# A change to a kernel

A Trainium2 kernel in raw Bass. Each change is traced through the code before it is run; then its result is given, and at the end why.

## The inputs

From the reference program:

~~~python
kernel_name = 'mk_xattn_ffn_d2_seqx_r8_12bbb5'
~~~

The reference program's inputs, by name, type and shape:

~~~text
x: float32 [4, 512, 128]
ctx_1024: float32 [4, 32, 128]
L0_xattn_ln_m_g: float32 [128]
L0_xattn_ln_m_b: float32 [128]
L0_xattn_ln_l_g: float32 [128]
L0_xattn_ln_l_b: float32 [128]
L0_xattn_Wq: float32 [128, 1024]
L0_xattn_Wkv: float32 [128, 2048]
L0_xattn_Wout: float32 [1024, 128]
L0_ffn_router_w: float32 [128, 8]
L0_ffn_router_b: float32 [8]
L0_ffn_w1: float32 [8, 128, 1024]
L0_ffn_w2: float32 [8, 512, 128]
L1_xattn_w_q: float32 [128, 128]
L1_xattn_w_kv: float32 [128, 16]
L1_xattn_w_concat: float32 [128, 128]
L1_ffn_Wr: float32 [128, 8]
L1_ffn_Wg: float32 [8, 128, 256]
L1_ffn_Wu: float32 [8, 128, 256]
L1_ffn_Wd: float32 [8, 256, 128]
~~~

## The kernel

This version passes the check below. Parts that the changes do not touch are left out, as marked.

~~~python
from contextlib import ExitStack
import concourse.bass as bass
from concourse import mybir
F32 = mybir.dt.float32
F32R = mybir.dt.float32r
I32 = mybir.dt.int32
U32 = mybir.dt.uint32
ALU = mybir.AluOpType
ACT = mybir.ActivationFunctionType
AX = mybir.AxisListType
P = 128
BANK = 512
EPS = 1e-5
class Steps:
    def __init__(self, sem, names):
        self.sem, self.names = sem, names
    def at(self, run, name):
        return self.sem, run * len(self.names) + self.names.index(name) + 1
def rounds(background, order, steps, lanes):
    for _ in range(steps):
        for job in background[:lanes]:
            try:
                name = next(job)
            except StopIteration:
                background.remove(job)
                continue
            if name is not None:
                order.append(name)
def build(nc, x, ctx, lnm_g, lnm_b, lnl_g, lnl_b, Wq, Wkv, Wout, rw, rb, w1, w2, cq, ckv, cc, Wr, Wg, Wu, Wd, out):
    B, S, D = x.shape
    M = ctx.shape[1]
    INNER = Wq.shape[1]
    DH = 64
    H = INNER // DH
    E = rw.shape[1]
    F_B = w2.shape[1]
    F_D = Wd.shape[1]
    HC = 16
    DC = D // HC
    TPB = S // P
    NT = B * TPB
    KT = S // P
    TOPS_OF = TPB + 1
    PAIRS = H // 2
    N = B * S
    ROW = D + 2
    TILES_B = (N - E) // P + E
    TILES_D = (2 * N - E) // P + E
    KNOWN = [B - 1, 2]
    EARLY = [-(-(KNOWN[0] * S - E * (P - 1)) // P), -(-(2 * KNOWN[1] * S - E * (P - 1)) // P) - 1]
    LAG = (1, 2)
    GROUP = 4
    OTS = GROUP + 2
    ALL = B * PAIRS
    assert D == P and B * M == P and S == BANK and HC * M == BANK
    with ExitStack() as stack:
        def sb(name, *shape, dt=F32):
            return stack.enter_context(nc.sbuf_tensor(name, [P, *shape], dt))
        def sem(name):
            return stack.enter_context(nc.semaphore(name))
        X = sb("X", NT, D)
        NRM = sb("NRM", TPB, ROW)
        WC = sb("WC", 4, D)
        WKREP = WC[:, 3, :]
        CTX, CTXN, CT = (WC[:, i, :] for i in range(3))
        STATS = sb("STATS", B, TPB, 6)
        MV = sb("MV", B, TPB, 2)
        RSTD = sb("RSTD", B, TPB)
        NMR = sb("NMR", B, TPB)
        MINUS_HALF = sb("MINUS_HALF", TPB)
        IDENT = sb("IDENT", P)
        ONES = sb("ONES", P)
        GAINS = sb("GAINS", 4)
        GROWS = WC[0:4, 3, :]
        XT = sb("XT", S)
        CTH = sb("CTH", P, dt=F32R)
        CTL = sb("CTL", P, dt=F32R)
        CTRAW = sb("CTRAW", P)
        WOUT = sb("WOUT", PAIRS, D)
        KCH = sb("KCH", PAIRS, P, dt=F32R)
        KCF = sb("KCF", PAIRS, P)
        TOPS = sb("TOPS", TPB, 2, 2)
        TOPT = sb("TOPT", P + 16 * TPB)
        MINUS = sb("MINUS", P, dt=F32R)
        with ExitStack() as queries:
            QF = queries.enter_context(nc.sbuf_tensor("QF", [P, GROUP, S], F32))
            TOPROW = queries.enter_context(nc.sbuf_tensor("TOPROW", [P, GROUP, S], F32R))
        BIG = sb("BIG", 3, KT * INNER)
        V = BIG[:, 1:3, :].rearrange("p k (t n) -> p k t n", t=KT)
        VC = sb("VC", B, PAIRS // GROUP, P)
        PT = sb("PT", 4, KT, S)
        PTT = PT[:, :, :, :].rearrange("p a k n -> p (a k n)").rearrange("p (r t h n) -> p r t h n", r=2, t=KT, h=2)
        PTC = sb("PTC", 2, 2, S)
        WA = PT[:, 0:2, :, :].rearrange("p a k n -> p (a k n)")[:, 0:3 * INNER]
        PSUMS = sb("PSUMS", 2, 2, S)
        ROWS_F = sb("ROWS_F", GROUP + 1, 32)
        REC = sb("REC", S)
        RECS = sb("RECS", S, dt=F32R)
        SPREAD_F = PT[:, 2, 0, :].rearrange("p (a n) -> p a n", a=GROUP)
        MINUS_F = PT[:, 2, 1, 0:P]
        SPREAD = sb("SPREAD", GROUP, P, dt=F32R)
        OT = sb("OT", OTS, S)
        RW = sb("RW", 2, E)
        RB = sb("RB", E)
        RBT = RB[:, :].unsqueeze(1).broadcast_to([P, TPB, E])
        TIE = sb("TIE", TPB, E)
        ROUT = sb("ROUT", 2, 6, TPB, E)
        RSM = sb("RSM", 2, 8, TPB)
        FILL = sb("FILL", TPB)
        PLACE = sb("PLACE", 2, 3, TPB, E)
        SLOT = sb("SLOT", 2, 2, TPB, dt=I32)
        RUN = sb("RUN", 2, NT + 1, E)
        LOWER = sb("LOWER", P)
        JP = sb("JP", TILES_D)
        TOKEN = sb("TOKEN", NT)
        EMPTY = sb("EMPTY", ROW)
        LIN = sb("LIN", E * NT)
        INCL = sb("INCL", E, E)
        TAB = sb("TAB", 4, E)
        ROW_OF = sb("ROW_OF", TILES_D, dt=I32)
        DONE = sb("DONE", E)
        NEXT = sb("NEXT", E)
        LINB = sb("LINB", TILES_D)
        W_OF = sb("W_OF", TILES_D, dt=I32)
        IDX = sb("IDX", 8, dt=I32)
        DUMP = sb("DUMP", TILES_D)
        KREP = PT[:, 1, 0, 0:P]
        VREP = sb("VREP", B, DC)
        with ExitStack() as first:
            def sb1(name, *shape):
                return first.enter_context(nc.sbuf_tensor(name, [P, *shape], F32R))
            WH = sb1("WH", 3, INNER)
            WL = sb1("WL", 3, INNER)
            XTH = sb1("XTH", 2, S)
            XTL = sb1("XTL", 2, S)
            QH = sb1("QH", 2, S)
            QL = sb1("QL", 2, S)
            KH = sb1("KH", 2, S)
            KL = sb1("KL", 2, S)
        W2ALL = sb("W2ALL", E * F_B)
        SIL = sb("SIL", 3, BANK)
        XGT = sb("XGT", 3, P)
        XG = sb("XG", 8, ROW)
        PASSED = sb("PASSED", TILES_D, E)
        SHIFT = sb("SHIFT", TILES_D, E)
        HAS = sb("HAS", E, NT)
        TAB8 = sb("TAB8", E, E)
        LINROW = sb("LINROW", 2, TILES_D)
        WS = sb("WS", 2, 2, BANK)
        YS = sb("YS", 8, P)
        CMASK = sb("CMASK", HC)
        CMASK4 = sb("CMASK4", 4)
        CTREP = PT[:, 0, 2, :].rearrange("p (b c k) -> p b c k", b=B, c=4)
        C_BUFS = PTC[:, :, :, :].rearrange("p a b n -> p (a b n)")
        KBD = C_BUFS[:, 0:B * P].rearrange("p (b h k) -> p b h k", b=B, h=4)
        TOPC = C_BUFS[:, BANK:2 * BANK].rearrange("p (t c n) -> p t c n", t=TPB, c=4)
        TOPROWC = C_BUFS[:, 2 * BANK:3 * BANK]
        MINUSC = C_BUFS[:, 3 * BANK:3 * BANK + P]
        VBD = C_BUFS[:, 3 * BANK + P:3 * BANK + P + B * 32].rearrange("p (b n) -> p b n", b=B)
        SUMBD = C_BUFS[:, 3 * BANK + P + B * 32:3 * BANK + P + (B + 1) * 32]
        PSUM = stack.enter_context(nc.psum_tensor("PSUM", [P, 8, BANK], F32))
        W1G, W1U = BIG[:, 0, :], BIG[:, 1, :]
        WGUALL = BIG[:, 0, :]
        WDALL = BIG[:, 1, 0:E * 2 * F_D]
        INTS = [PSUMS[:, 0, i, 0:E * NT].bitcast(I32) for i in range(2)]
        TOKEN_INTS = PSUMS[:, 0, 0, E * NT:E * NT + NT].bitcast(I32)
        NORMS = [BIG[:, 2, i * TPB * ROW:(i + 1) * TPB * ROW] for i in range(2 * B - 1)]
        NORM = [NORMS[b].rearrange("p (t n) -> p t n", t=TPB) for b in range(B)]
        NORM2 = [NORMS[B + b].rearrange("p (t n) -> p t n", t=TPB) for b in range(B - 1)] + [NRM[:, :, :]]
        FEAT = [OT[:, b, :] for b in range(B)]
        QT = [NORMS[b][:, 0:S] for b in range(B)]
        OC = PSUMS[:, :, 0, :]
        def dram(name, rows, width):
            return nc.dram_tensor(name, [rows, width], F32, kind="Internal").ap()
        LIST = [dram("lists_b", E * N + TILES_B * P, ROW), dram("lists_d", E * N + TILES_D * P, ROW)]
        RES = [dram("results_b", N + TILES_B * P, D), dram("results_d", 2 * N + TILES_D * P, D)]
# ... lines 177 to 183 left out
        cleared = [sem("cleared_b"), sem("cleared_d")]
        s_sent = [[sem(f"rows_{w}{i}") for i in "01"] for w in "bd"]
        s_x = [sem(f"list_tile_{i}") for i in range(8)]
# ... lines 187 to 189 left out
        CONST = Steps(sem("consts"), ["ident0", "ident", "half", "ones", "empty0", "empty", "topt", "minus0", "rows0", "spread0",
                                      "minus1", "minus2", "rows1", "rows", "rows_c0", "rows_c1", "rows_c", "iota0", "iota2", "iota1",
                                      "spread1", "spread", "tie", "lower", "incl0", "incl", "run", "next"])
        s_lin = sem("lin")
        s_jp = sem("jp")
# ... lines 195 to 198 left out
        RUN_OF = {name: i for i, name in enumerate(runs)}
        LN = Steps(sem("ln"), ["stats", "aggr"])
        LNP = Steps(sem("ln_pool"), ["eps", "less", "rstd", "bias"])
        s_nrm = sem("normed")
        LNB = [Steps(sem(f"ln_{b}"), ["stats", "aggr"]) for b in range(B)]
        LNBP = [Steps(sem(f"ln_pool_{b}"), ["eps", "less", "rstd", "bias"]) for b in range(B)]
# ... lines 205 to 209 left out
        TURN_OF = {name: i + 1 for i, name in enumerate(turns)}
        s_tr = sem("lane_turned")
        CTD = Steps(sem("ctx_dve"), ["ct", "low", "raw"])
        s_cth = sem("ctx_high")
        XTD = Steps(sem("features_dve"), ["feat", "low"])
# ... lines 215 to 240 left out
        s_copied, s_index = sem("row_copies"), sem("row_numbers")
        TABLES = Steps(sem("tables"), ["has", "used", "mul", "shift", "incl", "incl2", "passed", "moved", "row", "row_of",
                                       "exp", "w_of"])
        EARLY_TABLES = Steps(sem("early_tables"), ["has", "used", "mul", "shift", "incl", "incl2", "passed", "moved", "row",
                                                   "row_of", "exp", "w_of", "done", "next", "base"])
        s_dump = sem("dump_rows")
        s_tx, s_xt, s_fill, s_idx = sem("list_turned"), sem("list_kept"), sem("fill"), sem("row_index")
        s_ws = sem("expert_weights_kept")
        s_gu, s_sil, s_hid = sem("gate_up"), sem("silu"), sem("hidden")
        s_dn, s_ysc = sem("down"), sem("scaled")
        CMASKS = Steps(sem("masks"), ["one", "from", "head", "topc", "minus0", "minus1", "minus2", "minus3", "minus4"])
        CD = Steps(sem("kv_dve"), ["wk", "ctrep", "krep", "vrep", "mask4"])
        CP = Steps(sem("kv_pe"), ["k", "v"])
        s_kb, s_vb = sem("kb"), sem("vb")
        s_taken = [sem("taken_b"), sem("taken_d")]
        CPP = [Steps(sem(f"c_pe{b}"), ["turn", "q", "top", "topturn", "scores", "sums", "pv", "made"]) for b in range(B)]
        CPA = [Steps(sem(f"c_act{b}"), ["feat", "q", "toprow", "exp0", "exp1"]) for b in range(B)]
        CPD = [Steps(sem(f"c_dve{b}"), ["top0", "top1", "rec", "normed"]) for b in range(B)]
        s_cadd = sem("c_added")
        TAKES_BANKS = {"values", "context_values", "qk", "top", "max_turn", "scores", "context_scores", "context_sums", "spread", "out", "a_turn", "r0_turn", "r0_logits", "r0_run"}
        ITERATION = (
# ... lines 262 to 264 left out
        def put(i, at, name, a):
            beside[i].setdefault(at, []).append((name, a))
# ... lines 267 to 322 left out
        last = 2 * B - 1
        for at in ITERATION:
# ... lines 325 to 353 left out
        SCORED = {step: i + 1 for i, step in enumerate(scored)}
        def scores_of(i):
            return SCORED["scores", (i, KT - 1)]
        def context_of(g):
            return SCORED["context_scores", g]
# ... lines 359 to 366 left out
        def rows_done(which, b):
            return s_sent[which][b % 2], 16 * TPB * (which + 1) * (b // 2 + 1)
        def over_e(v):
            return v.unsqueeze(2).broadcast_to([P, TPB, E])
        def stage(which):
            FF, tiles = (F_B, TILES_B) if which == 0 else (F_D, TILES_D)
            return FF, tiles, 0 if which == 0 else TILES_B
        def tile_banks(which, j):
            if which == 0:
                return (3 if j == 1 else 7, (2, 0)[j % 2], (6, 5)[j % 2]) if j < EARLY[0] else (6 + j % 2, (2, 0)[j % 2], 4 + j % 2)
            return (6, 5)[j] if j < 2 else (7, 5)[j % 2], j % 3, (6, 4)[j % 2]
        def fetched(g):
            return s_x[g % 8], 16 * (g // 8 + 1)
        def scattered(g):
            return s_y[g % 8], 16 * (g // 8 + 1)
        def sync_program(sp):
# ... lines 383 to 394 left out
            sp.dma_start(RB[:, :], rb.rearrange("(a e) -> a e", a=1).broadcast_to([P, E])).then_inc(ld_r, 16)
            sp.wait_ge(*CONST.at(0, "empty"))
            for which in range(2):
                view = LIST[which].rearrange("(p n) w -> p n w", p=P)
                n = LIST[which].shape[0] // P
                for i in range(4):
                    a, z = i * n // 4, (i + 1) * n // 4
                    sp.dma_start(view[:, a:z, :], EMPTY[:, :].unsqueeze(1).broadcast_to([P, z - a, ROW])).then_inc(cleared[which], 16)
            sp.wait_ge(*CTD.at(0, "raw"))
            sp.wait_ge(s_vctx, 1)
# ... lines 405 to 407 left out
            sp.wait_ge(s_pv, (B - 1) * PAIRS)
# ... lines 409 to 414 left out
            def gates_of(first, end):
                sp.dma_start(W1G.rearrange("p (e n) -> p e n", e=E)[:, first:end, :],
                             w1[first:end, :, 0:F_B].rearrange("e p n -> p e n")).then_inc(ld_w1, 16)
# ... lines 418 to 421 left out
            for which in range(2):
# ... lines 423 to 426 left out
                for j in range(n_tiles):
# ... lines 428 to 431 left out
                    if before + j >= 8:
                        sp.wait_ge(s_ysc, before + j - 7)
                    at = sp.value_load(ROW_OF[0:1, j:j + 1], min_val=0, max_val=E * N + (n_tiles - 1) * P)
                    sp.dma_start(XG[:, (before + j) % 8, :], LIST[which][bass.ds(at, P), :]).then_inc(s_x[(before + j) % 8], 16)
                for g in range(before + n_tiles - 8, before + n_tiles):
                    sp.wait_ge(*scattered(g))
                sp.wait_ge(s_kb, B)
                sp.wait_ge(s_vb, B + 1)
# ... lines 440 to 446 left out
                if which == 0:
                    sp.wait_ge(s_dn, TILES_B)
                    for i, w in enumerate((Wg, Wu)):
                        sp.dma_start(WGUALL.rearrange("p (e a n) -> p a e n", e=E, a=2)[:, i],
# ... lines 451 to 458 left out
        def pool_program(pool):
            pool.memset(IDENT[:, :], 0.0).then_inc(CONST.sem, 1)
            pool.wait_ge(*CONST.at(0, "ident0"))
            pool.affine_select(out=IDENT[:, :], in_=IDENT[:, :], compare_op=ALU.not_equal, fill=1.0, base=0,
                               pattern=[[-1, P]], channel_multiplier=1).then_inc(CONST.sem, 1)
            pool.memset(MINUS_HALF[:, :], -0.5).then_inc(CONST.sem, 1)
            pool.memset(ONES[:, :], 1.0).then_inc(CONST.sem, 1)
            pool.memset(EMPTY[:, :], 0.0).then_inc(CONST.sem, 1)
            pool.wait_ge(*CONST.at(0, "empty0"))
            pool.memset(EMPTY[:, D:D + 1], -1.0).then_inc(CONST.sem, 1)
            pool.wait_ge(*CONST.at(0, "half"))
            def constants():
                pool.memset(TOPT[:, :], 0.0).then_inc(CONST.sem, 1)
                pool.memset(MINUS_F, 0.0).then_inc(CONST.sem, 1)
                pool.memset(ROWS_F[:, :, :], 1.0).then_inc(CONST.sem, 1)
                pool.memset(SPREAD_F, 0.0).then_inc(CONST.sem, 1)
                for k in range(2):
                    pool.wait_ge(*CONST.at(0, f"minus{k}"))
                    pool.affine_select(out=MINUS_F, in_=MINUS_F, compare_op=ALU.not_equal, fill=-1.0, base=-64 * k,
                                       pattern=[[0, P]], channel_multiplier=1).then_inc(CONST.sem, 1)
                pool.wait_ge(*CONST.at(0, "rows0"))
                pool.memset(ROWS_F[:, 0:GROUP, 0:GROUP], 0.0).then_inc(CONST.sem, 1)
                pool.wait_ge(*CONST.at(0, "rows1"))
                for p in range(GROUP):
                    last = pool.memset(ROWS_F[:, p, p:p + 1], 1.0)
                last.then_inc(CONST.sem, 1)
                pool.memset(ROWS_F[:, GROUP, 0:GROUP], 1.0).then_inc(CONST.sem, 1)
                pool.wait_ge(*CONST.at(0, "rows_c0"))
                pool.affine_select(out=ROWS_F[:, GROUP, 0:GROUP], in_=ROWS_F[:, GROUP, 0:GROUP], compare_op=ALU.is_ge, fill=0.0,
                                   base=0, pattern=[[-M, GROUP]], channel_multiplier=1).then_inc(CONST.sem, 1)
                pool.wait_ge(*CONST.at(0, "rows_c1"))
                pool.affine_select(out=ROWS_F[:, GROUP, 0:GROUP], in_=ROWS_F[:, GROUP, 0:GROUP], compare_op=ALU.is_ge, fill=0.0,
                                   base=M - 1, pattern=[[M, GROUP]], channel_multiplier=-1).then_inc(CONST.sem, 1)
                pool.iota(INTS[0][:, 0:TILES_D], [[P, TILES_D]], base=0, channel_multiplier=1).then_inc(CONST.sem, 1)
                pool.iota(TOKEN_INTS, [[S, B], [1, TPB]], base=0, channel_multiplier=TPB).then_inc(CONST.sem, 1)
                pool.iota(INTS[1][:, :], [[P, E * NT]], base=0, channel_multiplier=0).then_inc(CONST.sem, 1)
                for k in range(2):
                    pool.wait_ge(*CONST.at(0, f"spread{k}"))
                    for p in range(GROUP):
                        for half in range(2):
                            part = SPREAD_F[:, p, 64 * half:64 * half + 64]
                            last = pool.affine_select(out=part, in_=part, compare_op=ALU.not_equal, fill=1.0,
                                                      base=-(64 * k + 32 * half + p), pattern=[[0, 64]], channel_multiplier=1)
                    last.then_inc(CONST.sem, 1)
                for i in range(E):
                    last = pool.memset(TIE[:, :, i:i + 1], float(E - i))
                last.then_inc(CONST.sem, 1)
                pool.wait_ge(*CONST.at(0, "ones"))
                pool.affine_select(out=LOWER[:, :], in_=ONES[:, :], compare_op=ALU.is_gt, fill=0.0, base=0, pattern=[[1, P]],
                                   channel_multiplier=-1).then_inc(CONST.sem, 1)
                pool.memset(INCL[:, :, :], 1.0).then_inc(CONST.sem, 1)
                pool.wait_ge(*CONST.at(0, "incl0"))
                pool.affine_select(out=INCL[:, :, :], in_=INCL[:, :, :], compare_op=ALU.is_ge, fill=0.0, base=0,
                                   pattern=[[1, E], [-1, E]], channel_multiplier=0).then_inc(CONST.sem, 1)
                for which in range(2):
                    for i in range(E):
                        last = pool.memset(RUN[:, which, 0, i:i + 1], float(i * N))
                last.then_inc(CONST.sem, 1)
                pool.memset(NEXT[:, E - 1:E], float(N)).then_inc(CONST.sem, 1)
            def scale_and_bias(lane, made, normed, run, j, n, twice=False):
                pool.wait_ge(*lane.at(run, "aggr"))
                if run:
                    pool.wait_ge(normed, run)
                if twice:
                    pool.tensor_scalar(RSTD[:, j, 0:n], MV[:, j, 0:n, 1], 1.0 + EPS, EPS * EPS, ALU.mult, ALU.add).then_inc(made.sem, 1)
                else:
                    pool.tensor_scalar(RSTD[:, j, 0:n], MV[:, j, 0:n, 1], EPS, None, ALU.add).then_inc(made.sem, 1)
                pool.tensor_scalar(NMR[:, j, 0:n], MV[:, j, 0:n, 0], -1.0, None, ALU.mult).then_inc(made.sem, 1)
                pool.wait_ge(*made.at(run, "eps"))
                pool.tensor_tensor(RSTD[:, j, 0:n], RSTD[:, j, 0:n], MINUS_HALF[:, 0:n], ALU.pow).then_inc(made.sem, 1)
                pool.wait_ge(*made.at(run, "rstd"))
                pool.tensor_tensor(NMR[:, j, 0:n], NMR[:, j, 0:n], RSTD[:, j, 0:n], ALU.mult).then_inc(made.sem, 1)
            def send(which, b, rows, parts):
                for k, t in parts:
                    pool.indirect_dma_start(
                        LIST[which], bass.IndirectOffsetOnAxis(ap=SLOT[:, b % 2, k, t:t + 1].bitcast(U32), axis=0),
                        rows[k][:, t, :], None).then_inc(s_sent[which][b % 2], 16)
            def scatter(which, j):
                g = stage(which)[2] + j
                pool.wait_ge(s_idx, g + 1)
                pool.wait_ge(s_ysc, g + 1)
                pool.indirect_dma_start(
                    RES[which], bass.IndirectOffsetOnAxis(ap=IDX[:, g % 8:g % 8 + 1].bitcast(U32), axis=0),
                    YS[:, g % 8, :], None).then_inc(s_y[g % 8], 16)
            scale_and_bias(LN, LNP, s_nrm, RUN_OF["ctx"], 1, 1)
            scale_and_bias(LN, LNP, s_nrm, RUN_OF["a", 0], 0, TPB, twice=True)
            constants()
            for name, a, place, banks in order_a:
# ... lines 547 to 550 left out
                elif name == "r0_send":
                    pool.wait_ge(cleared[0], 64)
# ... lines 553 to 585 left out
                elif name == "kv_spread":
                    pool.wait_ge(*CD.at(0, "mask4"))
                    for b in range(B):
                        pool.tensor_tensor(KBD[:, b, :, :], CMASK4[:, :].unsqueeze(2).broadcast_to([P, 4, M]),
                                           KREP[:, b * M:(b + 1) * M].unsqueeze(1).broadcast_to([P, 4, M]), ALU.mult).then_inc(s_kb, 1)
                        pool.tensor_tensor(VBD[:, b, :].rearrange("p (h d) -> p h d", h=4),
                                           ROWS_F[:, GROUP, 0:4].unsqueeze(2).broadcast_to([P, 4, DC]),
                                           VREP[:, b, :].unsqueeze(1).broadcast_to([P, 4, DC]), ALU.mult).then_inc(s_vb, 1)
                elif name == "ev":
                    scatter(0, a)
            for j in range(EARLY[0], TILES_B):
                scatter(0, j)
            for name, a in order_c:
                if name == "c_scale":
                    scale_and_bias(LNB[a], LNBP[a], s_nrmb[a], 0, a, TPB)
                elif name == "r_scale":
                    scale_and_bias(LNB[a], LNBP[a], s_nrmb[a], 1, a, TPB)
                    pool.wait_ge(*CPP[a].at(0, "scores"))
                    pool.tensor_scalar(NORM[a][:, :, D], TOKEN[:, a * TPB:(a + 1) * TPB], 0.0, None, ALU.add).then_inc(s_index, 1)
                    pool.tensor_scalar(NORM2[a][:, :, D], TOKEN[:, a * TPB:(a + 1) * TPB], float(N), None, ALU.add).then_inc(s_index, 1)
                elif name == "r_front":
                    pool.wait_ge(cleared[1], 64)
                    pool.wait_ge(s_copied, a + 1)
                    pool.wait_ge(s_index, 2 * (a + 1))
                    pool.wait_ge(*RD1[a].at(0, "slot"))
                    send(1, a, [NORM[a], NORM2[a]], [(0, t) for t in range(TPB)])
# ... lines 612 to 616 left out
            def normalise(run, j, src, dst, n, made=LNP, normed=s_nrm):
                act.wait_ge(*made.at(run, "bias"))
                for t in range(n):
                    last = act.activation(dst(t), src(t), ACT.Identity, scale=RSTD[:, j, t:t + 1], bias=NMR[:, j, t:t + 1])
                last.then_inc(normed, 1)
            def x_of(b):
                return lambda t: X[:, b * TPB + t, :]
            def nrm(t):
                return NRM[:, t, 0:D]
            normalise(RUN_OF["ctx"], 1, lambda t: CTX, lambda t: CTXN, 1)
            def round_weights(w, ld):
                act.wait_ge(ld, 16)
                act.activation(WH[:, w, :], WA[:, w * INNER:(w + 1) * INNER], ACT.Copy).then_inc(s_wh, 1)
            def round_context_keys(part):
                act.wait_ge(s_kc, part + 1)
                act.activation(KCH[:, part * GROUP:(part + 1) * GROUP, :].rearrange("p n m -> p (n m)"), PSUM[:, 7 - part, :],
                               ACT.Copy).then_inc(s_kch, 1)
            def keep_weights(which, j):
                FF, n_tiles, before = stage(which)
                g = before + j
                if j in (0, EARLY[which]):
                    act.wait_ge(*(TABLES if j else EARLY_TABLES).at(which, "w_of"))
                if j == 0:
                    act.wait_ge(*((ld_w1, 48) if which == 0 else (ld_d1, 32)))
                if g >= 2:
                    act.wait_ge(s_gu, g - 1)
                n = 2 * FF // BANK
                at = act.value_load(W_OF[0:1, j:j + 1], min_val=0, max_val=(E - 1) * BANK)
                act.activation(WS[:, g % 2, 0:n, :], BIG[:, 0:n, bass.ds(at, BANK)], ACT.Copy).then_inc(s_ws, 1)
            def silu(which, j):
                FF, n_tiles, before = stage(which)
                g = before + j
                act.wait_ge(s_gu, g + 1)
                if g >= 3:
                    act.wait_ge(s_dn, g - 2)
                act.activation(SIL[:, g % 3, 0:FF], PSUM[:, tile_banks(which, j)[1], 0:FF], ACT.Silu).then_inc(s_sil, 1)
            def experts(which, first):
                n_tiles = stage(which)[1]
                keep_weights(which, first)
                keep_weights(which, first + 1)
                for j in range(first, n_tiles):
                    silu(which, j)
                    if j + 2 < n_tiles:
                        keep_weights(which, j + 2)
# ... lines 661 to 665 left out
            def split_features(b):
                k = b % 2
                act.wait_ge(*XTD.at(b, "feat"))
                if b >= 2:
                    act.wait_ge(s_qk, (b - 1) * PAIRS)
                    act.wait_ge(s_vp, (b - 1) * KT)
                act.activation(XTH[:, k, :], XT[:, :], ACT.Copy).then_inc(s_xth, 1)
# ... lines 673 to 795 left out
        def vector_program(dve):
            def x_of(b):
                return lambda t: X[:, b * TPB + t, :]
            def features(b, bank):
                dve.wait_ge(s_tr, TURN_OF["a", b])
                dve.wait_ge(s_gk, 1)
                if b > 0:
                    dve.wait_ge(s_xth, b)
                    dve.wait_ge(*XTD.at(b - 1, "low"))
                if b > 2:
                    dve.wait_ge(*RP0.at(b - 3, "logits"))
                dve.tensor_scalar(XT[:, :], PSUM[:, bank, :], GAINS[:, 0:1], GAINS[:, 1:2], ALU.mult, ALU.add).then_inc(XTD.sem, 1)
            def split_features(b):
                k = b % 2
                dve.wait_ge(s_xth, b + 1)
                dve.wait_ge(*XTD.at(b, "feat"))
                dve.tensor_tensor(XTL[:, k, :], XT[:, :], XTH[:, k, :].bitcast(F32), ALU.subtract).then_inc(XTD.sem, 1)
            def mean_and_variance(run, j, src, n, lane=LN, normed=s_nrm):
                if run:
                    dve.wait_ge(normed, run)
                for t in range(n):
                    last = dve.bn_stats(STATS[:, j, t, :], src(t))
                last.then_inc(lane.sem, 1)
                dve.wait_ge(*lane.at(run, "stats"))
                for t in range(n):
                    last = dve.bn_aggr(MV[:, j, t, :], STATS[:, j, t, :])
                last.then_inc(lane.sem, 1)
# ... lines 823 to 828 left out
            def rest_of_weights(w, nth):
                dve.wait_ge(s_wh, nth)
                dve.tensor_tensor(WL[:, w, :], WA[:, w * INNER:(w + 1) * INNER], WH[:, w, :].bitcast(F32), ALU.subtract).then_inc(s_wl, 1)
            def keep_context_keys(part):
                dve.wait_ge(s_kch, part + 1)
                dve.tensor_copy(KCF[:, part * GROUP:(part + 1) * GROUP, :].rearrange("p n m -> p (n m)"),
                                PSUM[:, 7 - part, :]).then_inc(s_kcf, 1)
# ... lines 836 to 862 left out
            def route(which, step, b, steps, run, rows, bank):
# ... lines 864 to 867 left out
                def after(name):
                    dve.wait_ge(*steps.at(run, name))
                def tell(i):
                    i.then_inc(steps.sem, 1)
# ... lines 872 to 932 left out
                else:
                    dve.wait_ge(s_jp, 2)
                    after("rc")
                    tell(dve.tensor_scalar(rows[0][:, :, D], TOKEN[:, b * TPB:(b + 1) * TPB], 0.0, None, ALU.add))
                    tell(dve.tensor_copy(rows[0][:, :, D + 1], rc))
            def add_to_x(b, bank, made, added, before):
                xb = X[:, b * TPB:(b + 1) * TPB, :]
                dve.wait_ge(*made)
                if before:
                    dve.wait_ge(*before)
                dve.tensor_tensor(xb, xb, PSUM[:, bank, :].rearrange("p (t n) -> p t n", t=TPB), ALU.add).then_inc(added, 1)
            def tables(which, early, part):
# ... lines 945 to 952 left out
                def after(name):
                    dve.wait_ge(*steps.at(run, name))
                def tell(i):
                    i.then_inc(steps.sem, 1)
# ... lines 957 to 1014 left out
            TABLE_PARTS = ("used", "shift", "passed", "moved", "rows", "columns")
            def dump_rows(which):
                FF, n_tiles, before = stage(which)
                if which == 1:
                    dve.wait_ge(s_idx, TILES_B)
                dve.tensor_scalar(DUMP[:, 0:n_tiles], JP[:, 0:n_tiles], float((which + 1) * N + 1), None, ALU.add).then_inc(s_dump, 1)
            def keep_x(which, j):
                g = stage(which)[2] + j
                r = g % 8
                dve.wait_ge(s_tx, g + 1)
                if g >= 3:
                    dve.wait_ge(s_gu, g - 2)
                dve.tensor_copy(XGT[:, g % 3, :], PSUM[:, tile_banks(which, j)[0], 0:P]).then_inc(s_xt, 1)
                o = FILL[:, g % TPB:g % TPB + 1]
                dve.wait_ge(*fetched(g))
                dve.wait_ge(s_dump, which + 1)
                if g >= TPB:
                    dve.wait_ge(s_idx, g - TPB + 1)
                dve.tensor_scalar(o, XG[:, r, D:D + 1], 0.0, DUMP[:, j:j + 1], ALU.is_lt, ALU.mult).then_inc(s_fill, 1)
                dve.wait_ge(s_fill, g + 1)
                if g >= 8:
                    dve.wait_ge(*scattered(g - 8))
                dve.tensor_tensor(IDX[:, r:r + 1], o, XG[:, r, D:D + 1], ALU.add).then_inc(s_idx, 1)
            def gated(which, j):
                FF, n_tiles, before = stage(which)
                bank = tile_banks(which, j)[1]
                up = PSUM[:, bank + 1, :] if FF == BANK else PSUM[:, bank, FF:2 * FF]
                sl = SIL[:, (before + j) % 3, 0:FF]
                dve.wait_ge(s_sil, before + j + 1)
                dve.tensor_tensor(sl, sl, up, ALU.mult).then_inc(s_hid, 1)
            def scaled(which, j):
                g = stage(which)[2] + j
                dve.wait_ge(s_dn, g + 1)
                if g >= 8:
                    dve.wait_ge(*scattered(g - 8))
                dve.tensor_scalar(YS[:, g % 8, :], PSUM[:, tile_banks(which, j)[2], 0:D], XG[:, g % 8, D + 1:D + 2], None,
                                  ALU.mult).then_inc(s_ysc, 1)
            def experts(which, first):
                n_tiles = stage(which)[1]
                keep_x(which, first)
                keep_x(which, first + 1)
                for j in range(first, n_tiles + LAG[which]):
                    if which == 1 and j < len(TABLE_PARTS):
                        tables(which, False, TABLE_PARTS[j])
                    if j < n_tiles:
                        gated(which, j)
                    if j + 2 < n_tiles:
                        keep_x(which, j + 2)
                    if j >= first + LAG[which]:
                        scaled(which, j - LAG[which])
            for name, a, place, banks in order_a:
                if name == "context_kept":
                    keep_context_keys(a)
                elif name == "counters":
                    dve.wait_ge(*CONST.at(0, "iota0"))
                    dve.tensor_copy(JP[:, :], INTS[0][:, 0:TILES_D]).then_inc(s_jp, 1)
                    dve.wait_ge(*CONST.at(0, "iota2"))
                    dve.tensor_copy(TOKEN[:, :], TOKEN_INTS).then_inc(s_jp, 1)
                    dve.wait_ge(*CONST.at(0, "iota1"))
                    dve.tensor_copy(LIN[:, :], INTS[1][:, :]).then_inc(s_lin, 1)
                elif name == "qk":
                    dve.wait_ge(s_qkh, 3 * a + 2)
# ... lines 1077 to 1146 left out
                elif name == "e_tables":
                    for part in (TABLE_PARTS[0:4], (), ("columns",), ("done",))[a]:
                        tables(0, True, part)
                    if a == 2:
                        dump_rows(0)
# ... lines 1152 to 1159 left out
                elif name == "kv_copies":
                    dve.wait_ge(ld_c, 48)
                    dve.tensor_copy(WKREP.rearrange("p (h d) -> p h d", h=HC),
                                    WC[:, 2, 0:DC].unsqueeze(1).broadcast_to([P, HC, DC])).then_inc(CD.sem, 1)
                    dve.wait_ge(s_pv, ALL - 1)
                    dve.wait_ge(s_ps, 3 * (ALL - 1))
# ... lines 1166 to 1175 left out
            def take_back(which, k, b):
                xb = X[:, b * TPB:(b + 1) * TPB, :]
                dve.wait_ge(s_back[k][b], 32 if which == 1 and k == 0 else 16)
                if k:
                    dve.wait_ge(s_taken[which], b + 1)
                else:
                    dve.wait_ge(*((s_add, 2 * (b + 1)) if which == 0 else (s_cadd, b + 1)))
                dve.tensor_tensor(xb, xb, PT[:, 2 * k, b, :].rearrange("p (t n) -> p t n", t=TPB), ALU.add).then_inc(s_taken[which], 1)
            for name, a in order_c:
# ... lines 1185 to 1220 left out
                elif name == "e_tables":
                    for part in TABLE_PARTS + ("done",):
                        tables(1, True, part)
                    dump_rows(1)
# ... lines 1225 to 1228 left out
        def tensor_program(pe):
            free = {i: None for i in range(8)}
            def claim(*banks):
                for bank in banks:
                    if free[bank]:
                        pe.wait_ge(*free[bank])
            def release(banks, by):
                for bank in banks:
                    free[bank] = by
            def turned(bank, src, n, done):
                claim(bank)
                for t in range(n):
                    last = pe.transpose(PSUM[:, bank, t * P:(t + 1) * P], src(t), IDENT[:, :])
                last.then_inc(done, 1)
            def three(dst, aH, aL, bH, bL):
                pe.matmul(dst, aH, bH, start=True, stop=False)
                pe.matmul(dst, aH, bL, start=False, stop=False)
                return pe.matmul(dst, aL, bH, start=False, stop=True)
            def keep_busy(bank, n):
                claim(bank)
                for _ in range(n):
                    pe.matmul(PSUM[:, bank, :], MINUS[:, :], SPREAD[:, :, :], start=True, stop=True)
            column = [{}, {}]
            def read_column(which, j):
                column[which][j] = pe.value_load(W_OF[0:1, j:j + 1], min_val=0, max_val=(E - 1) * BANK)
            def turn_x(which, j):
                g = stage(which)[2] + j
                bank = tile_banks(which, j)[0]
                pe.wait_ge(*fetched(g))
                claim(bank)
                if j in (0, EARLY[which]):
                    pe.wait_ge(*(TABLES if j else EARLY_TABLES).at(which, "w_of"))
                    read_column(which, j)
                pe.transpose(PSUM[:, bank, 0:P], XG[:, g % 8, 0:D], IDENT[:, :]).then_inc(s_tx, 1)
                free[bank] = s_xt, g + 1
            def gate_up(which, j):
                FF, n_tiles, before = stage(which)
                g = before + j
                bank = tile_banks(which, j)[1]
                both = (bank, bank + 1) if FF == BANK else (bank,)
                pe.wait_ge(s_xt, g + 1)
                claim(*both)
                pe.wait_ge(s_ws, g + 1)
                for f in range(2 * FF // P):
                    n, c = divmod(f * P, BANK)
                    last = pe.matmul(PSUM[:, bank + n, c:c + P], WS[:, g % 2, n, c:c + P], XGT[:, g % 3, :], start=True, stop=True)
                if j + 1 < n_tiles and j + 1 != EARLY[which]:
                    read_column(which, j + 1)
                last.then_inc(s_gu, 1)
                release(both, (s_hid, g + 1))
# ... lines 1279 to 1292 left out
            def experts(which, first):
                n_tiles = stage(which)[1]
                turn_x(which, first)
                turn_x(which, first + 1)
                for j in range(first, n_tiles + LAG[which]):
                    if j < n_tiles:
                        gate_up(which, j)
                    if j + 2 < n_tiles:
                        turn_x(which, j + 2)
                    if j >= first + LAG[which]:
                        down(which, j - LAG[which])
# ... lines 1304 to 1313 left out
            def turn_nrm(run, bank, free_by):
                pe.wait_ge(s_nrm, run + 1)
                turned(bank, lambda t: NRM[:, t, 0:D], TPB, s_tr)
                free[bank] = free_by
            def context_keys(part):
                claim(7 - part)
                for pr in range(part * GROUP, (part + 1) * GROUP):
                    c = slice(pr * P, (pr + 1) * P)
                    last = three(PSUM[:, 7 - part, pr % GROUP * P:(pr % GROUP + 1) * P], WH[:, 1, c], WL[:, 1, c], CTH[:, :], CTL[:, :])
                last.then_inc(s_kc, 1)
                free[7 - part] = s_kcf, part + 1
# ... lines 1325 to 1627 left out
            def _(eng):
                sync_program(eng)
            @block.gpsimd
            def _(eng):
                pool_program(eng)
            @block.scalar
            def _(eng):
                scalar_program(eng)
            @block.vector
            def _(eng):
                vector_program(eng)
            @block.tensor
            def _(eng):
                tensor_program(eng)
_INS = ['x', 'ctx_1024', 'L0_xattn_ln_m_g', 'L0_xattn_ln_m_b', 'L0_xattn_ln_l_g', 'L0_xattn_ln_l_b', 'L0_xattn_Wq',
        'L0_xattn_Wkv', 'L0_xattn_Wout', 'L0_ffn_router_w', 'L0_ffn_router_b', 'L0_ffn_w1', 'L0_ffn_w2', 'L1_xattn_w_q',
        'L1_xattn_w_kv', 'L1_xattn_w_concat', 'L1_ffn_Wr', 'L1_ffn_Wg', 'L1_ffn_Wu', 'L1_ffn_Wd']
def kernel(**inputs):
# ... lines 1646 to 1651 left out
    for name in _INS:
        a = _np.ascontiguousarray(inputs[name])
        arrays[f"in_{name}"] = a
        args.append(nc.dram_tensor(f"in_{name}", a.shape, _mybir.dt.from_np(a.dtype), kind="ExternalInput").ap())
    shape = _np.shape(inputs["x"])
    args.append(nc.dram_tensor("out_x", shape, _mybir.dt.float32, kind="ExternalOutput").ap())
# ... lines 1658 to 1660 left out
~~~

## The check

Each version is built for the chip and then run in the instruction-level simulator with its race detector on. The run must end, and the outputs must be finite and agree with the reference within bounds. A version can fail by a data race, a semaphore race, a deadlock, NaN or inf, wrong values, a read of memory that it has not written, or a refusal by the build. The simulator fills memory that was never written with NaN and refuses most reads of bytes that still belong to an earlier tile.

## Change 1, to the kernel above

~~~diff
--- before.py
+++ after.py
@@ -50,6 +50,7 @@
     EARLY = [-(-(KNOWN[0] * S - E * (P - 1)) // P), -(-(2 * KNOWN[1] * S - E * (P - 1)) // P) - 1]
     LAG = (1, 2)
     GROUP = 4
+    RING = 12
     OTS = GROUP + 2
     ALL = B * PAIRS
     assert D == P and B * M == P and S == BANK and HC * M == BANK
@@ -106,12 +107,10 @@
         TIE = sb("TIE", TPB, E)
         ROUT = sb("ROUT", 2, 6, TPB, E)
         RSM = sb("RSM", 2, 8, TPB)
-        FILL = sb("FILL", TPB)
         PLACE = sb("PLACE", 2, 3, TPB, E)
         SLOT = sb("SLOT", 2, 2, TPB, dt=I32)
         RUN = sb("RUN", 2, NT + 1, E)
         LOWER = sb("LOWER", P)
-        JP = sb("JP", TILES_D)
         TOKEN = sb("TOKEN", NT)
         EMPTY = sb("EMPTY", ROW)
         LIN = sb("LIN", E * NT)
@@ -122,8 +121,8 @@
         NEXT = sb("NEXT", E)
         LINB = sb("LINB", TILES_D)
         W_OF = sb("W_OF", TILES_D, dt=I32)
-        IDX = sb("IDX", 8, dt=I32)
-        DUMP = sb("DUMP", TILES_D)
+        LIST_ROWS = [E * N + TILES_B * P, E * N + TILES_D * P]
+        NUMBERS = [sb(f"NUMBERS_{w}", LIST_ROWS[i] // P, dt=I32)[:, :] for i, w in enumerate("bd")]
         KREP = PT[:, 1, 0, 0:P]
         VREP = sb("VREP", B, DC)
         with ExitStack() as first:
@@ -140,7 +139,7 @@
         W2ALL = sb("W2ALL", E * F_B)
         SIL = sb("SIL", 3, BANK)
         XGT = sb("XGT", 3, P)
-        XG = sb("XG", 8, ROW)
+        XG = sb("XG", RING, ROW)
         PASSED = sb("PASSED", TILES_D, E)
         SHIFT = sb("SHIFT", TILES_D, E)
         HAS = sb("HAS", E, NT)
@@ -172,8 +171,8 @@
         OC = PSUMS[:, :, 0, :]
         def dram(name, rows, width):
             return nc.dram_tensor(name, [rows, width], F32, kind="Internal").ap()
-        LIST = [dram("lists_b", E * N + TILES_B * P, ROW), dram("lists_d", E * N + TILES_D * P, ROW)]
-        RES = [dram("results_b", N + TILES_B * P, D), dram("results_d", 2 * N + TILES_D * P, D)]
+        LIST = [dram("lists_b", LIST_ROWS[0], ROW), dram("lists_d", LIST_ROWS[1], ROW)]
+        RES = [dram("results_b", N + LIST_ROWS[0], D), dram("results_d", 2 * N + LIST_ROWS[1], D)]
         x_v = x.rearrange("b (p t) d -> p b t d", p=P)
         out_v = out.rearrange("b (p t) d -> p b t d", p=P)
         ld_x = [sem(f"ld_x{b}") for b in range(B)]
@@ -187,8 +186,8 @@
         s_y = [sem(f"result_rows_{i}") for i in range(8)]
         s_back = [[sem(f"back_b{b}") for b in range(B)], [sem(f"back_d{b}") for b in range(B)]]
         s_stored = sem("stored")
-        CONST = Steps(sem("consts"), ["ident0", "ident", "half", "ones", "empty0", "empty", "topt", "minus0", "rows0", "spread0",
-                                      "minus1", "minus2", "rows1", "rows", "rows_c0", "rows_c1", "rows_c", "iota0", "iota2", "iota1",
+        CONST = Steps(sem("consts"), ["ident0", "ident", "half", "ones", "empty", "numbers", "topt", "minus0", "rows0", "spread0",
+                                      "minus1", "minus2", "rows1", "rows", "rows_c0", "rows_c1", "rows_c", "iota2", "iota1",
                                       "spread1", "spread", "tie", "lower", "incl0", "incl", "run", "next"])
         s_lin = sem("lin")
         s_jp = sem("jp")
@@ -243,8 +242,7 @@
                                        "exp", "w_of"])
         EARLY_TABLES = Steps(sem("early_tables"), ["has", "used", "mul", "shift", "incl", "incl2", "passed", "moved", "row",
                                                    "row_of", "exp", "w_of", "done", "next", "base"])
-        s_dump = sem("dump_rows")
-        s_tx, s_xt, s_fill, s_idx = sem("list_turned"), sem("list_kept"), sem("fill"), sem("row_index")
+        s_tx, s_xt = sem("list_turned"), sem("list_kept")
         s_ws = sem("expert_weights_kept")
         s_gu, s_sil, s_hid = sem("gate_up"), sem("silu"), sem("hidden")
         s_dn, s_ysc = sem("down"), sem("scaled")
@@ -405,6 +403,10 @@
             sp.dma_start(WC[:, 0, :], cq).then_inc(ld_c, 16)
             sp.dma_start(WC[:, 1, :], cc).then_inc(ld_c, 16)
             sp.dma_start(WC[:, 2, 0:2 * DC], ckv).then_inc(ld_c, 16)
+            for which in range(2):
+                view = LIST[which].rearrange("(p n) w -> p n w", p=P)
+                sp.wait_ge(cleared[which], 64)
+                sp.dma_start(view[:, :, D:D + 1], NUMBERS[which].bitcast(F32).unsqueeze(2)).then_inc(cleared[which], 16)
             sp.wait_ge(s_pv, (B - 1) * PAIRS)
             sp.dma_start(W1U.rearrange("p (e n) -> p e n", e=E), w1[:, :, F_B:].rearrange("e p n -> p e n")).then_inc(ld_w1, 16)
             sp.wait_ge(s_qk, ALL)
@@ -429,10 +431,12 @@
                         sp.wait_ge(*TABLES.at(which, "row_of"))
                         for b in (B - 2, B - 1):
                             sp.wait_ge(*rows_done(which, b))
+                    if before + j >= RING:
+                        sp.wait_ge(*scattered(before + j - RING))
                     if before + j >= 8:
-                        sp.wait_ge(s_ysc, before + j - 7)
+                        sp.wait_ge(*fetched(before + j - 8))
                     at = sp.value_load(ROW_OF[0:1, j:j + 1], min_val=0, max_val=E * N + (n_tiles - 1) * P)
-                    sp.dma_start(XG[:, (before + j) % 8, :], LIST[which][bass.ds(at, P), :]).then_inc(s_x[(before + j) % 8], 16)
+                    sp.dma_start(XG[:, (before + j) % RING, :], LIST[which][bass.ds(at, P), :]).then_inc(s_x[(before + j) % 8], 16)
                 for g in range(before + n_tiles - 8, before + n_tiles):
                     sp.wait_ge(*scattered(g))
                 sp.wait_ge(s_kb, B)
@@ -464,8 +468,10 @@
             pool.memset(MINUS_HALF[:, :], -0.5).then_inc(CONST.sem, 1)
             pool.memset(ONES[:, :], 1.0).then_inc(CONST.sem, 1)
             pool.memset(EMPTY[:, :], 0.0).then_inc(CONST.sem, 1)
-            pool.wait_ge(*CONST.at(0, "empty0"))
-            pool.memset(EMPTY[:, D:D + 1], -1.0).then_inc(CONST.sem, 1)
+            for which in range(2):
+                n = LIST_ROWS[which] // P
+                last = pool.iota(NUMBERS[which], [[1, n]], base=(which + 1) * N, channel_multiplier=n)
+            last.then_inc(CONST.sem, 1)
             pool.wait_ge(*CONST.at(0, "half"))
             def constants():
                 pool.memset(TOPT[:, :], 0.0).then_inc(CONST.sem, 1)
@@ -489,7 +495,6 @@
                 pool.wait_ge(*CONST.at(0, "rows_c1"))
                 pool.affine_select(out=ROWS_F[:, GROUP, 0:GROUP], in_=ROWS_F[:, GROUP, 0:GROUP], compare_op=ALU.is_ge, fill=0.0,
                                    base=M - 1, pattern=[[M, GROUP]], channel_multiplier=-1).then_inc(CONST.sem, 1)
-                pool.iota(INTS[0][:, 0:TILES_D], [[P, TILES_D]], base=0, channel_multiplier=1).then_inc(CONST.sem, 1)
                 pool.iota(TOKEN_INTS, [[S, B], [1, TPB]], base=0, channel_multiplier=TPB).then_inc(CONST.sem, 1)
                 pool.iota(INTS[1][:, :], [[P, E * NT]], base=0, channel_multiplier=0).then_inc(CONST.sem, 1)
                 for k in range(2):
@@ -535,10 +540,9 @@
                         rows[k][:, t, :], None).then_inc(s_sent[which][b % 2], 16)
             def scatter(which, j):
                 g = stage(which)[2] + j
-                pool.wait_ge(s_idx, g + 1)
                 pool.wait_ge(s_ysc, g + 1)
                 pool.indirect_dma_start(
-                    RES[which], bass.IndirectOffsetOnAxis(ap=IDX[:, g % 8:g % 8 + 1].bitcast(U32), axis=0),
+                    RES[which], bass.IndirectOffsetOnAxis(ap=XG[:, g % RING, D:D + 1].bitcast(U32), axis=0),
                     YS[:, g % 8, :], None).then_inc(s_y[g % 8], 16)
             scale_and_bias(LN, LNP, s_nrm, RUN_OF["ctx"], 1, 1)
             scale_and_bias(LN, LNP, s_nrm, RUN_OF["a", 0], 0, TPB, twice=True)
@@ -549,7 +553,7 @@
                 elif name == "r0_rstd":
                     scale_and_bias(LN, LNP, s_nrm, RUN_OF["r0", a], 0, TPB)
                 elif name == "r0_send":
-                    pool.wait_ge(cleared[0], 64)
+                    pool.wait_ge(cleared[0], 80)
                     pool.wait_ge(*RD0.at(a, "wt0"))
                     send(0, a, [NRM], [(0, t) for t in range(TPB)])
                 elif name == "scores" and a[1] in ((1, 2, 3) if a[0] < ALL - 1 else (1,)):
@@ -601,10 +605,10 @@
                 elif name == "r_scale":
                     scale_and_bias(LNB[a], LNBP[a], s_nrmb[a], 1, a, TPB)
                     pool.wait_ge(*CPP[a].at(0, "scores"))
-                    pool.tensor_scalar(NORM[a][:, :, D], TOKEN[:, a * TPB:(a + 1) * TPB], 0.0, None, ALU.add).then_inc(s_index, 1)
-                    pool.tensor_scalar(NORM2[a][:, :, D], TOKEN[:, a * TPB:(a + 1) * TPB], float(N), None, ALU.add).then_inc(s_index, 1)
+                    pool.tensor_scalar(NORM[a][:, :, D].bitcast(I32), TOKEN[:, a * TPB:(a + 1) * TPB], 0.0, None, ALU.add).then_inc(s_index, 1)
+                    pool.tensor_scalar(NORM2[a][:, :, D].bitcast(I32), TOKEN[:, a * TPB:(a + 1) * TPB], float(N), None, ALU.add).then_inc(s_index, 1)
                 elif name == "r_front":
-                    pool.wait_ge(cleared[1], 64)
+                    pool.wait_ge(cleared[1], 80)
                     pool.wait_ge(s_copied, a + 1)
                     pool.wait_ge(s_index, 2 * (a + 1))
                     pool.wait_ge(*RD1[a].at(0, "slot"))
@@ -931,9 +935,9 @@
                         after("sum")
                         tell(dve.reciprocal(rc, sm))
                 else:
-                    dve.wait_ge(s_jp, 2)
+                    dve.wait_ge(s_jp, 1)
                     after("rc")
-                    tell(dve.tensor_scalar(rows[0][:, :, D], TOKEN[:, b * TPB:(b + 1) * TPB], 0.0, None, ALU.add))
+                    tell(dve.tensor_scalar(rows[0][:, :, D].bitcast(I32), TOKEN[:, b * TPB:(b + 1) * TPB], 0.0, None, ALU.add))
                     tell(dve.tensor_copy(rows[0][:, :, D + 1], rc))
             def add_to_x(b, bank, made, added, before):
                 xb = X[:, b * TPB:(b + 1) * TPB, :]
@@ -1013,28 +1017,12 @@
                                                   op0=ALU.add, op1=ALU.subtract))
                     tell(dve.tensor_scalar(LINB[0:1, 0:n_tiles - n], LIN[0:1, 0:n_tiles - n], DONE[0:1, 0:1], None, ALU.add))
             TABLE_PARTS = ("used", "shift", "passed", "moved", "rows", "columns")
-            def dump_rows(which):
-                FF, n_tiles, before = stage(which)
-                if which == 1:
-                    dve.wait_ge(s_idx, TILES_B)
-                dve.tensor_scalar(DUMP[:, 0:n_tiles], JP[:, 0:n_tiles], float((which + 1) * N + 1), None, ALU.add).then_inc(s_dump, 1)
             def keep_x(which, j):
                 g = stage(which)[2] + j
-                r = g % 8
                 dve.wait_ge(s_tx, g + 1)
                 if g >= 3:
                     dve.wait_ge(s_gu, g - 2)
                 dve.tensor_copy(XGT[:, g % 3, :], PSUM[:, tile_banks(which, j)[0], 0:P]).then_inc(s_xt, 1)
-                o = FILL[:, g % TPB:g % TPB + 1]
-                dve.wait_ge(*fetched(g))
-                dve.wait_ge(s_dump, which + 1)
-                if g >= TPB:
-                    dve.wait_ge(s_idx, g - TPB + 1)
-                dve.tensor_scalar(o, XG[:, r, D:D + 1], 0.0, DUMP[:, j:j + 1], ALU.is_lt, ALU.mult).then_inc(s_fill, 1)
-                dve.wait_ge(s_fill, g + 1)
-                if g >= 8:
-                    dve.wait_ge(*scattered(g - 8))
-                dve.tensor_tensor(IDX[:, r:r + 1], o, XG[:, r, D:D + 1], ALU.add).then_inc(s_idx, 1)
             def gated(which, j):
                 FF, n_tiles, before = stage(which)
                 bank = tile_banks(which, j)[1]
@@ -1047,7 +1035,7 @@
                 dve.wait_ge(s_dn, g + 1)
                 if g >= 8:
                     dve.wait_ge(*scattered(g - 8))
-                dve.tensor_scalar(YS[:, g % 8, :], PSUM[:, tile_banks(which, j)[2], 0:D], XG[:, g % 8, D + 1:D + 2], None,
+                dve.tensor_scalar(YS[:, g % 8, :], PSUM[:, tile_banks(which, j)[2], 0:D], XG[:, g % RING, D + 1:D + 2], None,
                                   ALU.mult).then_inc(s_ysc, 1)
             def experts(which, first):
                 n_tiles = stage(which)[1]
@@ -1066,8 +1054,6 @@
                 if name == "context_kept":
                     keep_context_keys(a)
                 elif name == "counters":
-                    dve.wait_ge(*CONST.at(0, "iota0"))
-                    dve.tensor_copy(JP[:, :], INTS[0][:, 0:TILES_D]).then_inc(s_jp, 1)
                     dve.wait_ge(*CONST.at(0, "iota2"))
                     dve.tensor_copy(TOKEN[:, :], TOKEN_INTS).then_inc(s_jp, 1)
                     dve.wait_ge(*CONST.at(0, "iota1"))
@@ -1147,8 +1133,6 @@
                 elif name == "e_tables":
                     for part in (TABLE_PARTS[0:4], (), ("columns",), ("done",))[a]:
                         tables(0, True, part)
-                    if a == 2:
-                        dump_rows(0)
                 elif name == "table":
                     tables(0, False, TABLE_PARTS[a])
                 elif name == "ek":
@@ -1221,7 +1205,6 @@
                 elif name == "e_tables":
                     for part in TABLE_PARTS + ("done",):
                         tables(1, True, part)
-                    dump_rows(1)
             experts(1, 0)
             for k in range(2):
                 for b in range(B):
@@ -1259,7 +1242,7 @@
                 if j in (0, EARLY[which]):
                     pe.wait_ge(*(TABLES if j else EARLY_TABLES).at(which, "w_of"))
                     read_column(which, j)
-                pe.transpose(PSUM[:, bank, 0:P], XG[:, g % 8, 0:D], IDENT[:, :]).then_inc(s_tx, 1)
+                pe.transpose(PSUM[:, bank, 0:P], XG[:, g % RING, 0:D], IDENT[:, :]).then_inc(s_tx, 1)
                 free[bank] = s_xt, g + 1
             def gate_up(which, j):
                 FF, n_tiles, before = stage(which)
~~~

### Trace

1. The diff in order.
 - `RING = 12`; `FILL`, `JP`, `IDX`, `DUMP` go; `LIST_ROWS`, `NUMBERS` come.
 - `XG` grows from 8 to 12 slots, which moves the tensors allocated after it.
 - `LIST` keeps its size; `RES` grows.
 - `CONST` loses "empty0" and "iota0" and gains "numbers"; `s_dump`, `s_fill`, `s_idx` go.
 - Sync writes column D of both lists from `NUMBERS`, `cleared` reaching 80. XG loads wait for `scattered(g - RING)` and `fetched(g - 8)`.
 - Pool: iotas into `NUMBERS`, the JP iota goes, `scatter` takes its index from XG, column D becomes int32, the sends wait for 80.
 - Vector: `s_jp` 1, int32 column D, no index work in `keep_x`, no `dump_rows`; `scaled` and, on the Tensor engine, `turn_x` use `g % RING`.

2. Sizes. `B * M == P` and `HC * M == BANK` give M = 32, B = 4, so N = 2048, TPB = 4, NT = 16. With E = 8, F_B = 512, INNER = 1024 (an inference that fits W1G in one BIG row), TILES_B = 23, TILES_D = 39, EARLY = [5, 8]. LIST_ROWS = 16384 + 2944 = 19328 and 16384 + 4992 = 21376, so n is 151 and 167.

3. CONST order. Pool increments: IDENT memset 1, select 2, half 3, ones 4, empty 5, last NUMBERS iota 6, topt 7. The list reads ident0, ident, half, ones, empty, numbers, topt. Later, rows_c is followed by the TOKEN iota ("iota2") and INTS[1] ("iota1"). Every increment matches.

4. Does sync read `NUMBERS` before it is written? Sync waits on "empty" (5), not on "numbers" (6). Before the new DMA it also waits on `CTD.at(0, "raw")` and `s_vctx`. CTD's first step is the turned context, which follows `normalise(... "ctx")`, which waits on `made.at(run, "bias")`. Pool issues those LNP steps after both iotas. The Trainium skill says each Q7 core finishes its share of one instruction before starting the next, and that completion needs all eight cores and drained writes. So a completed later instruction covers the iotas. The exact lines for CTD are left out, but "raw" is its third step on the Vector engine. The missing direct wait closes through that chain.

5. List initialisation. Four clears of 16 each bring `cleared` to 64. Sync waits for 64, sends one DMA of 16, and the sends wait for 80. No other increment is printed, so 80 means everything landed. Both views use `(p n)`, so row p*n + i gets (which+1)*N + p*n + i. The copy has 128 × 151 or 128 × 167 runs of 4 bytes, at most 1336 per engine plus one, far below 65,535. Small runs cost time only.

6. Result bounds. The largest number for list 0 is 2048 + 19327 = 21375, and RES[0] has 21376 rows. For list 1 it is 4096 + 21375 = 25471 of 25472. Dump rows start at N and 2N, above the token rows. Inside one scatter the 128 list rows differ, so indices do not repeat. `EMPTY` leaves the weight column 0, and only columns 0:D are transposed, so integer bits never reach the matmul.

7. Integer column. TOKEN is fp32; tensor_scalar writes through `.bitcast(I32)`, same element size, into SBUF. Values are below 4096 and exact. The rows then travel only by DMA, which leaves their bits as they are. `SLOT` shows int32 offsets already in use. TOKEN is now the only printed `s_jp` increment, and the wait becomes 1. A left-out use of JP in `tables` cannot be ruled out, nor is any indicated.

8. XG slots by hand. g = 0 to 7: no new wait. g = 8: `fetched(0)` is s_x[0] ≥ 16, then slot 8. g = 12: `scattered(0)` is s_y[0] ≥ 16, `fetched(4)`, then slot 0. g = 20: `scattered(8)` is s_y[0] ≥ 32. Could scatter 16 supply part of that 32? scatter(16) needs `s_ysc` 17, and `scaled` for 16 waits for `scattered(8)`, so it cannot. Scattered(g-12) implies the transpose, the weight read by `scaled` and the index read are over. Last trip g = 61: `scattered(49)`, slot 1. Closed.

9. Removed waits. `keep_x` loses `fetched(g)`; it waits on `s_tx`, and PE waited on `fetched(g)` before that transpose. `scaled` reads XG after `s_dn`, downstream of the same wait. `scatter` follows `s_ysc`. YS reuse still waits on `scattered(g - 8)`.

10. Deadlock? Sync at g = 12 needs scatter(0,0), which is an "ev" item, while tiles 0 to 4 were loaded already. Scatters 5 and up follow order_a in pool and need only tiles already fetched. At g = 23, `scattered(11)` was issued in phase B, and sync has waited for that phase's last eight. At g = 35, `scattered(23)` needs tile 0 of phase D. No cycle appears.

11. Overlay. XG lies in the region that follows the closed `first` stack, and that region aliases WH to KL, if allocation is stack-like. From that base: WH 0, WL 12288, XTH 24576, XTL 28672, QH 32768, QL 36864, KH 40960, KL 45056, end 49152. XG starts at 24064 and ended at 28224; it now ends at 30304. PASSED moves to 30304, SHIFT to 31552–32800, HAS to 32800, TAB8 to 33312, LINROW to 33568–33880, WS to 33888–42080, YS to 42080–46176. The total with the masks is 46256, under 49152, so this region does not raise the peak. The other growth is 1272 − 360 = 912 bytes.

12. Does that move break ordering? HAS lay at 30720, in XTL[:, 1], live until the last projection of batch 3; it now lies in QH[:, 0], read by the scores of an even pair. Early tables may begin during the last batch. If they begin after the final projection but before pair 30's scores end, HAS would race with PE. The placement of "e_tables" and the waits in `tables` are left out, so this stays open. WS already overlaid QH and QL and YS already reached KH, so expert work had to follow the scores there.

13. Weighing. Numbers, bounds, ring reuse and semaphore counts close. The riskiest new access is the XG reload, closed by `sp.wait_ge(*scattered(before + j - RING))`. What remains is the shifted overlay of HAS and its neighbours, possible only if the unseen placement is early; it would show as a data race. The forecast leans to a pass.

Verdict before the run: it passes the check (chance of passing: 60 in 100).

### Result

The version was refused by the build.

~~~text
ValueError: Your last dimension for lists_b ap.ap=[[130, 19328]] isn't contiguous! This results in O(n) DMAs for 1 element each. Fix or silence with `dma_start(..., allow_slow_non_contiguous=True)` or `with nc.allow_non_contiguous_dma(reason=...)`, which add [1, 1] padding
  line 1641, in kernel: build(nc, *args)
  line 1610, in build: @block.sync
  line 1612, in _: sync_program(eng)
  line 409, in sync_program: sp.dma_start(view[:, :, D:D + 1], NUMBERS[which].bitcast(F32).unsqueeze(2)).then_inc(cleared[which], 16)
~~~

## Trying a fix

The build refuses the new `sp.dma_start(view[:, :, D:D + 1], ...)`. The row width is ROW = D + 2 = 130 and `lists_b` has 16384 + 23 * 128 = 19328 rows. The one-column slice folds to `[[130, 19328]]`: its only remaining dimension steps 130 elements, so every element is a run of its own. The same line serves `lists_d` in the second trip. A repair that does not silence the message has to give the destination a last dimension of step 1 and the source as many elements. Columns D and D + 1 are neighbours, and an empty row's weight is already 0, so writing the pair (number, 0) does this and keeps the list contents. Silencing the message would keep the one-element runs. `NUMBERS` therefore holds pairs, and sync waits for "numbers" directly, because "empty" counts neither the iotas nor the new memsets.

~~~diff
--- before.py
+++ after.py
@@ -123,5 +123,5 @@
         W_OF = sb("W_OF", TILES_D, dt=I32)
         LIST_ROWS = [E * N + TILES_B * P, E * N + TILES_D * P]
-        NUMBERS = [sb(f"NUMBERS_{w}", LIST_ROWS[i] // P, dt=I32)[:, :] for i, w in enumerate("bd")]
+        NUMBERS = [sb(f"NUMBERS_{w}", LIST_ROWS[i] // P, 2, dt=I32)[:, :, :] for i, w in enumerate("bd")]
         KREP = PT[:, 1, 0, 0:P]
         VREP = sb("VREP", B, DC)
@@ -406,6 +406,7 @@
             for which in range(2):
                 view = LIST[which].rearrange("(p n) w -> p n w", p=P)
+                sp.wait_ge(*CONST.at(0, "numbers"))
                 sp.wait_ge(cleared[which], 64)
-                sp.dma_start(view[:, :, D:D + 1], NUMBERS[which].bitcast(F32).unsqueeze(2)).then_inc(cleared[which], 16)
+                sp.dma_start(view[:, :, D:D + 2], NUMBERS[which].bitcast(F32)).then_inc(cleared[which], 16)
             sp.wait_ge(s_pv, (B - 1) * PAIRS)
             sp.dma_start(W1U.rearrange("p (e n) -> p e n", e=E), w1[:, :, F_B:].rearrange("e p n -> p e n")).then_inc(ld_w1, 16)
@@ -471,5 +472,6 @@
             for which in range(2):
                 n = LIST_ROWS[which] // P
-                last = pool.iota(NUMBERS[which], [[1, n]], base=(which + 1) * N, channel_multiplier=n)
+                pool.memset(NUMBERS[which].bitcast(F32)[:, :, 1], 0.0)
+                last = pool.iota(NUMBERS[which][:, :, 0], [[1, n]], base=(which + 1) * N, channel_multiplier=n)
             last.then_inc(CONST.sem, 1)
             pool.wait_ge(*CONST.at(0, "half"))
~~~

The destination becomes rows of step 130 with an inner run of two adjacent elements, which answers the refusal for both lists. Memset and iota write disjoint elements, and the direct wait covers both. The pairs add (151 + 167) * 4 = 1272 bytes per partition; the printed tensors still total about 211000 of about 212,800 bytes before padding. The moved overlay of HAS and left-out uses of JP remain possible second faults, so a pass is only moderately likely. Chance of passing: 60 in 100.

The patched version passed the check.

The run confirms that pairs of adjacent elements end the refusal, and both lists build and pass; the patched version was not run on a chip. The patch cures the fault for the check and keeps the change's design. It does not lower the number of short runs: each list row still takes one run of its own, now of two elements (8 bytes) in place of one (4 bytes). It gives up 1272 bytes per partition and stores each weight's zero again. The direct wait on "numbers" was not tested alone, so its need is not proven. No other printed store has this shape.

## Why change 1 failed

The deciding rule, that a DMA operand whose last dimension is not contiguous is refused unless permitted, comes from the build's message. The Trainium skill's page on DMA gives the ground for it: such a dimension lowers to one descriptor per element. Before the change the marker in column D travelled inside the whole rows copied from `EMPTY`, whose last dimension has step 1, so no printed store took a single column.

On a chip. The build refuses this version, so no program exists and nothing reaches a chip.

The trace in hindsight. Step 5 went wrong. It counted "128 × 151 or 128 × 167 runs of 4 bytes" and ended "Small runs cost time only." The count is right and stays below 65,535, but the step took a legal descriptor count for a legal operand and never wrote out the folded pattern of the slice.

Step 13 inherited the error: it called the XG reload the riskiest access and passed over the new store. Step 12 left its doubt about `HAS` open. The patched version enlarges only `NUMBERS`, which is allocated before the `first` stack, so the overlay inside that region is the same, and its run reported no race. Step 4 argued that a chain orders the iotas before sync reads `NUMBERS`; the patched version waits on "numbers" directly, and whether the chain alone suffices was not run.

To carry over. When a change to a raw Bass kernel adds a DMA that takes one column of a wider row, write out the folded pattern as [step, count]: if the innermost step is above 1, expect this builder to refuse it unless the call is marked as allowed, even when the descriptor count is far below the hardware limit, as it was here.
